# A change to a kernel

A Trainium2 kernel in Tile. Each change is traced through the code before it is run; then its result is given, and at the end why.

## The inputs

From the reference program:

~~~python
kernel_name = 'mk_gnn_preln_d1_gnn_r8_1a2732'
def setup_inputs(seed: int=0):
    np.random.seed(seed)
    _w = jnp.asarray
    def _rec_inputs():
        import jax
        import jax.numpy as jnp
        _gk = jax.random.key(seed)
        x = -0.0001394 + 0.9999 * jax.random.normal(jax.random.fold_in(_gk, 1), (6250, 768), jnp.float32)
        src = jax.random.randint(jax.random.fold_in(_gk, 2), (100000,), 0, 6250, jnp.int32)
        dst = jax.random.randint(jax.random.fold_in(_gk, 3), (100000,), 0, 6250, jnp.int32)
        _o = jnp.argsort(dst, stable=True)
        src = src[_o]
        dst = dst[_o]
        return (x, src, dst)
    x, src, dst = _rec_inputs()
    def _L0_gnn_setup():
        import jax, jax.numpy as jnp
        import numpy as np
        N = 6250
        E = 200000
        IN_DIM = 768
        HID = 256
        OUT_DIM = 768
        HEADS = 4
        NEG_SLOPE = 0.2
        def gat_conv(x, src, dst, W, a_src, a_dst, bias, heads):
            n = x.shape[0]
            h = (x @ W).reshape(n, heads, -1)
            alpha_s = (h * a_src[None]).sum(-1)
            alpha_d = (h * a_dst[None]).sum(-1)
            e = jax.nn.leaky_relu(alpha_s[src] + alpha_d[dst], NEG_SLOPE)
            m = jax.ops.segment_max(e, dst, num_segments=n)
            e = jnp.exp(e - m[dst])
            denom = jax.ops.segment_sum(e, dst, num_segments=n)
            alpha = e / (denom[dst] + 1e-16)
            out = jax.ops.segment_sum(h[src] * alpha[:, :, None], dst, num_segments=n)
            return out.reshape(n, -1) + bias
        key = jax.random.key(seed)
        ks = jax.random.split(key, 12)
        C1 = HID // HEADS
        x = jax.random.normal(ks[0], (N, IN_DIM), dtype=jnp.float32)
        edge_index = jax.random.randint(ks[1], (2, E), 0, N, dtype=jnp.int64)
        sc = lambda f: 1.0 / np.sqrt(f)
        W1 = jax.random.normal(ks[2], (IN_DIM, HEADS * C1), jnp.float32) * sc(IN_DIM)
        a_src1 = jax.random.normal(ks[3], (HEADS, C1), jnp.float32) * sc(C1)
        a_dst1 = jax.random.normal(ks[4], (HEADS, C1), jnp.float32) * sc(C1)
        b1 = jnp.zeros((HEADS * C1,), jnp.float32)
        W2 = jax.random.normal(ks[5], (HID, HID), jnp.float32) * sc(HID)
        a_src2 = jax.random.normal(ks[6], (1, HID), jnp.float32) * sc(HID)
        a_dst2 = jax.random.normal(ks[7], (1, HID), jnp.float32) * sc(HID)
        b2 = jnp.zeros((HID,), jnp.float32)
        Wm1 = jax.random.normal(ks[8], (HID, HID), jnp.float32) * sc(HID)
        bm1 = jnp.zeros((HID,), jnp.float32)
        Wm2 = jax.random.normal(ks[9], (HID, OUT_DIM), jnp.float32) * sc(HID)
        bm2 = jnp.zeros((OUT_DIM,), jnp.float32)
        return {'x': x, 'edge_index': edge_index, 'W1': W1, 'a_src1': a_src1, 'a_dst1': a_dst1, 'b1': b1, 'W2': W2, 'a_src2': a_src2, 'a_dst2': a_dst2, 'b2': b2, 'Wm1': Wm1, 'bm1': bm1, 'Wm2': Wm2, 'bm2': bm2}
    _L0_gnn_all = _L0_gnn_setup()
    _L0_gnn_in = {k: v for k, v in _L0_gnn_all.items() if k in ('W1', 'a_src1', 'a_dst1', 'b1', 'W2', 'a_src2', 'a_dst2', 'b2', 'Wm1', 'bm1', 'Wm2', 'bm2')}
    del _L0_gnn_all
    return {'x': x, 'src': src, 'dst': dst, 'L0_gnn_W1': _L0_gnn_in['W1'], 'L0_gnn_a_src1': _L0_gnn_in['a_src1'], 'L0_gnn_a_dst1': _L0_gnn_in['a_dst1'], 'L0_gnn_b1': _L0_gnn_in['b1'], 'L0_gnn_W2': _L0_gnn_in['W2'], 'L0_gnn_a_src2': _L0_gnn_in['a_src2'], 'L0_gnn_a_dst2': _L0_gnn_in['a_dst2'], 'L0_gnn_b2': _L0_gnn_in['b2'], 'L0_gnn_Wm1': _L0_gnn_in['Wm1'], 'L0_gnn_bm1': _L0_gnn_in['bm1'], 'L0_gnn_Wm2': _L0_gnn_in['Wm2'], 'L0_gnn_bm2': _L0_gnn_in['bm2']}
~~~

## The kernel

This version passes the check below. Parts that the changes do not touch are left out, as marked.

~~~python
from contextlib import ExitStack
from types import SimpleNamespace
import concourse.bass as bass
import concourse.tile as tile
from concourse import mybir
from concourse.bass import ds
from concourse.masks import make_identity
from concourse._compat import with_exitstack
F32 = mybir.dt.float32
BF16 = mybir.dt.bfloat16
I32 = mybir.dt.int32
U8 = mybir.dt.uint8
AF = mybir.ActivationFunctionType
ALU = mybir.AluOpType
AX = mybir.AxisListType
P = 128
N = 6250
E = 100000
IN_DIM = 768
HID = 256
OUT_DIM = 768
SLOPE = 0.2
EPS = 1e-5
BIG = 1e30
NT = -(-N // P)
NQ = 4 * NT
TPG = 4
NG = NQ
LEAD = 2 * P
EP = NG * TPG * P
NET = NG * TPG
FIRST = LEAD // P
LAST = -(-(LEAD + E) // P)
NU = NG // 2
AHEAD = 8
BY_ROWS = {"sync": (5, 32)}
SLACK = 7
PAD_DST = 1 << 20
LIMIT = 20.0
TPC = 8
CH = P * TPC
NCH = EP // CH
PAIR = 2 * P
SINGLE = {}
for name_, (rows_, _) in BY_ROWS.items():
    steps_ = -(-PAIR // rows_)
    SINGLE[name_] = range(steps_ + SLACK, NET // 2, steps_)
SINGLES = [k for r in SINGLE.values() for k in r]
# ... lines 49 to 71 left out
):
    nc = tc.nc
    KI = IN_DIM // P
    KH = HID // P
    def pool(name, bufs, **kw):
        return ctx.enter_context(tc.tile_pool(name=name, bufs=bufs, **kw))
# ... lines 78 to 80 left out
    ps = edges_stack.enter_context(tc.tile_pool(name="ps", bufs=2, space=bass.MemoryType.PSUM))
    def bcast(src, n, off=0):
        return bass.AP(tensor=src.tensor, offset=src.offset + off, ap=[[0, P], [1, n]])
    ident = const.tile([P, P], F32, name="ident")
    make_identity(nc, ident)
    iota = const.tile([P, P], F32, name="iota")
    nc.gpsimd.iota(iota, pattern=[[1, P]], base=0, channel_multiplier=0,
                   allow_small_or_imprecise_dtypes=True)
    pidx = const.tile([P, 1], F32, name="pidx")
    nc.gpsimd.iota(pidx, pattern=[[0, 1]], base=0, channel_multiplier=1,
                   allow_small_or_imprecise_dtypes=True)
    wbase = const.tile([P, NG, TPG], F32, name="wbase")
    nc.gpsimd.iota(wbase, pattern=[[32, NG], [0, TPG]], base=-64, channel_multiplier=0,
                   allow_small_or_imprecise_dtypes=True)
    iota_ps = ps.tile([P, P], F32, name="iota_ps", bufs=1)
    nc.vector.tensor_copy(iota_ps, iota)
    eps_c = const.tile([P, 1], F32, name="eps_c")
    nc.vector.memset(eps_c, EPS)
    idle = const.tile([P, 4 * P], BF16, name="idle")
    nc.vector.memset(idle, 0.0)
    ones_c = const.tile([P, 1], F32, name="ones_c")
    nc.vector.memset(ones_c, 1.0)
    keep = const.tile([P, 4], F32, name="keep")
# ... lines 104 to 106 left out
    src_i = const.tile([P, NET], I32, name="src_i")
    dst_f = const.tile([P, NET], F32, name="dst_f")
    dcol = const.tile([P, NET], F32, name="dcol")
    place_d = {layer: dram.tile([len(SINGLES), PAIR], I32, name=f"place_d{layer}") for layer in (1, 2)}
    dmod_d = dram.tile([NCH, CH], BF16, name="dmod_d")
    flags = const.tile([P, 4], F32, name="flags")
    heads = {1: 4, 2: 1}
    RW = {1: 4 * (HID // 4 + 1), 2: HID + 2}
    TW = {1: RW[1] + 4, 2: RW[2]}
    table, sd = {}, {}
    for layer, H in heads.items():
        table[layer] = dram.tile([NT * P, TW[layer]], F32, name=f"table{layer}")
        sd[layer] = const.tile([P, NT, 2 * H], F32, name=f"sd{layer}")
    def with_scores(ps, wp, W, WT, A, K, H, name):
        loaded = weights_in(wp, WT, A, K, H, name)
        w = wp.tile([P, K, HID + 2 * H], F32, name=name)
        nc.sync.dma_start(w[:, :, :HID], W.rearrange("(k p) f -> p k f", p=P))
        scores_in(ps, w, *loaded, K, H)
        return w
    def weights_in(wp, WT, A, K, H, name):
        a = wp.tile([P, KH, 2 * H], F32, name=f"{name}a")
        nc.scalar.dma_start(a, A.rearrange("(j p) h -> p j h", p=P))
        wt = wp.tile([P, KH, K * P], F32, name=f"{name}T")
        nc.sync.dma_start(wt, WT.rearrange("(j p) f -> p j f", p=P))
        return wt, a
    def scores_in(ps, w, wt, a, K, H):
        nc.vector.tensor_copy(w[:, :, HID:], scores(ps, wt, a, K, H))
    def scores(ps, wt, a, K, H):
        p = ps.tile([P, K, 2 * H], F32, name="aps", tag="e")
        for k in range(K):
            for j in range(KH):
                nc.tensor.matmul(p[:, k], wt[:, j, k * P:(k + 1) * P], a[:, j],
                                 start=(j == 0), stop=(j == KH - 1))
        return p
    def in_parts(eng, parts, f, a, b):
        eng.tensor_copy(parts[0], f)
        eng.tensor_sub(a, f, parts[0])
        eng.tensor_copy(parts[1], a)
        eng.tensor_sub(b, a, parts[1])
        eng.tensor_copy(parts[2], b)
    def runs(n):
        return [(a, b) for a, b in ((0, n // 16 * 16), (n // 16 * 16, n)) if a < b]
    def load_x(xp, i):
        n = min(P, N - i * P)
        t = xp.tile([P, IN_DIM], F32, name="xt", tag="xt")
        if n < P:
            nc.vector.memset(t, 0.0)
        for a, b in runs(n):
            nc.sync.dma_start(t[a:b], x[i * P + a:i * P + b])
        return t, n
    def heads_row(row):
        return row[:, :RW[1]].rearrange("p (h c) -> p h c", h=4)
    def edge_places(ones):
        dst_i = ones.tile([P, NET], I32, name="dst_i")
        dri = ones.tile([NCH, CH], I32, name="dri")
        for to, of in ((dst_i, dst_cols), (dri, dst_rows), (src_i, src_cols)):
# ... lines 163 to 165 left out
        for layer in bT:
# ... lines 167 to 169 left out
        b = ones.tile([P, OUT_DIM // P], F32, name="b")
# ... lines 171 to 173 left out
        drm = ones.tile([NCH, CH], BF16, name="drm")
# ... lines 175 to 183 left out
        some = ones.tile([n, PAIR], I32, name="some")
        at = 0
# ... lines 186 to 190 left out
        for layer in (1, 2):
# ... lines 192 to 195 left out
        bp = ones.tile([P, 3, OUT_DIM // P], BF16, name="bp")
        rest = ones.tile([P, 2, OUT_DIM // P], F32, name="brest")
# ... lines 198 to 201 left out
    bT = {layer: const.tile([P, KH], F32, name=f"bT{layer}") for layer in (1, 2)}
    gp = edges_stack.enter_context(tc.tile_pool(name="gathered", bufs=AHEAD + 2))
    rowsp = edges_stack.enter_context(tc.tile_pool(name="rows", bufs=3))
    maskp = edges_stack.enter_context(tc.tile_pool(name="masks", bufs=6))
    keptp = edges_stack.enter_context(tc.tile_pool(name="kept", bufs=1))
    kept = [keptp.tile([P, TW[1]], F32, name=f"kept{t}") for t in range(NT)]
    bm2_d = dram.tile([3, OUT_DIM], BF16, name="bm2_d")
    mask_d = dram.tile([NU * P, 8 * P], BF16, name="mask_d")
    edges_stack.enter_context(tc.manual_schedule())
    with tc.tile_pool(name="w1p", bufs=1) as wp, tc.tile_pool(name="x1", bufs=6) as xp, \
            tc.tile_pool(name="wk1", bufs=3) as wk, tc.tile_pool(name="once", bufs=1) as ones:
        xs, xTs, means, cents, rs = {}, {}, {}, {}, {}
        def fetch_x(i):
            xs[i], _ = load_x(xp, i)
        def fetch_xT(i):
            xTs[i] = xp.tile([P, KI, P], F32, name="xTt")
            nc.sync.dma_start(xTs[i], xT[i].rearrange("p (k n) -> p k n", k=KI))
        def moments(i):
            xt = xs.pop(i)
            stats = wk.tile([P, 2, nc.vector.BN_STATS_DIM], F32, name="stats")
            for j in range(2):
                nc.vector.bn_stats(stats[:, j], xt[:, j * 384:(j + 1) * 384])
            mv = wk.tile([P, 2], F32, name="mv")
            nc.vector.bn_aggr(mv, stats)
            std = wk.tile([P, 1], F32, name="std")
            nc.scalar.activation(std, mv[:, 1:2], AF.Sqrt, bias=eps_c)
            rstd = wk.tile([P, 1], F32, name="rstd", bufs=4)
            means[i] = mv, std, rstd
        def spread_means(i):
            mv, std, rstd = means[i]
            nc.vector.reciprocal(rstd, std)
            m_ps = ps.tile([P, P], F32, name="mean_ps", tag="n")
            nc.tensor.transpose(m_ps, mv[:, 0:1].to_broadcast([P, P]), ident)
            means[i] = m_ps, rstd
        def centre(i):
            m_ps, rstd = means.pop(i)
            c = wk.tile([P, KI, P], F32, name="cent", bufs=2)
            nc.vector.tensor_sub(c, xTs.pop(i), m_ps.unsqueeze(1).to_broadcast([P, KI, P]))
            r = wk.tile([P, KI, P], F32, name="r", bufs=2)
            nc.scalar.activation(r, c, AF.Relu)
            rs[i] = r, rstd
        def features1(i):
            r, rstd = rs.pop(i)
            h_ps = ps.tile([P, HID], F32, name="h_ps", tag="o", bufs=3)
            for k in range(KI):
                if (i, k) == (1, 2):
                    spread_means(2)
                nc.tensor.matmul(h_ps, r[:, k], w1[:, k], start=(k == 0), stop=(k == KI - 1))
            return h_ps, rstd
        def keep1(i, h_ps, rstd):
# ... lines 252 to 254 left out
            ha = wk.tile([P, 8, HID // 4], F32, name="ha", bufs=2)
# ... lines 256 to 259 left out
            else:
                nc.gpsimd.tensor_tensor(four, of, a1b, ALU.mult)
                for n in (HID // 8, HID // 16):
                    hb = wk.tile([P, 8, n], F32, name=f"ha{n}", bufs=2 if n > 16 else 4)
# ... lines 264 to 266 left out
        def scores1(i):
            nc.vector.tensor_reduce(sd[1][:, i], halves.pop(i), AX.X, ALU.add)
            nc.scalar.activation(kept[i][:, RW[1]:], sd[1][:, i, :4], AF.Copy)
        def store1(i):
            nc.sync.dma_start(table[1][i * P:(i + 1) * P], kept[i])
# ... lines 272 to 274 left out
        warm_ps = ps.tile([P, 4 * P], F32, name="warm_ps", tag="o", bufs=3)
        def warm(n):
            for _ in range(n):
                nc.tensor.matmul(warm_ps, idle[:, :P], idle, start=True, stop=True)
# ... lines 279 to 282 left out
        w1 = wp.tile([P, KI, HID], F32, name="w1")
# ... lines 284 to 288 left out
        a1b = wp.tile([P, 2, 4, HID // 4], F32, name="a1b")
# ... lines 290 to 334 left out
    def prepare(wk, layer, H):
        s, d = sd[layer][:, :, :H], sd[layer][:, :, H:]
        rho = wk.tile([P, NT, H], F32, name="rho")
        nc.scalar.activation(rho, d, AF.Exp, scale=SLOPE - 1.0)
        parts = wk.tile([P, NT, H, 3], BF16, name="parts")
        nc.vector.tensor_copy(parts[:, :, :, 0], rho)
        r1 = wk.tile([P, NT, H], F32, name="r1")
        nc.vector.tensor_sub(r1, rho, parts[:, :, :, 0])
        nc.vector.tensor_copy(parts[:, :, :, 1], r1)
        r2 = wk.tile([P, NT, H], F32, name="r2")
        nc.vector.tensor_sub(r2, r1, parts[:, :, :, 1])
        nc.vector.tensor_copy(parts[:, :, :, 2], r2)
        win = wk.tile([P, NG + 4, 3 * H], BF16, name="win")
        pv = parts.rearrange("p n h k -> p n (h k)").unsqueeze(2)
        for q in range(4):
            r = slice(32 * q, 32 * q + 32)
            to = win[r, q:q + NG].rearrange("p (n j) k -> p n j k", j=4)
            of = pv[r].to_broadcast([32, NT, 4, 3 * H])
            if q % 2:
                nc.scalar.activation(to, of, AF.Copy)
            else:
                nc.vector.tensor_copy(to, of)
        nc.vector.memset(win[64:96, 0:2], 0.0)
        nc.vector.memset(win[96:128, 0:3], 0.0)
        nc.vector.memset(win[0:32, NG:NG + 4], 0.0)
        e1 = wk.tile([P, NT, H], F32, name="e1")
        nc.scalar.activation(e1, s, AF.Exp)
        e2 = wk.tile([P, NT, H], F32, name="e2")
        nc.scalar.activation(e2, s, AF.Exp, scale=SLOPE)
        v = wk.tile([P, NT, H], F32, name="v")
        nc.vector.tensor_mul(v, e2, rho)
        own = wk.tile([P, NT, H], F32, name="own")
        nc.vector.tensor_max(own, v, e1)
        nc.vector.tensor_reduce(flags[:, layer - 1:layer], sd[layer].rearrange("p n k -> p (n k)"),
                                AX.X, ALU.max, apply_absolute_value=True)
        return SimpleNamespace(win=win, own=own)
    drow, mask = {}, {}
    def fetch_rows(r):
        if r < NET // 16:
            drow[r] = rowsp.tile([P, 16 * P], BF16, name="drow")
            nc.sync.dma_start(drow[r], bcast(dmod_d, 16 * P, r * 16 * P))
    def fetch_mask(u):
        if u < NU:
            mask[u] = maskp.tile([P, 8 * P], BF16, name="mask")
            nc.sync.dma_start(mask[u], mask_d[u * P:(u + 1) * P])
    def layer_edges(layer, H, node, pre, matched):
        C = HID // H
        with tc.tile_pool(name=f"eg{layer}", bufs=4) as eg, \
                tc.tile_pool(name=f"hw{layer}", bufs=8) as hwp, \
                tc.tile_pool(name=f"sum{layer}", bufs=4) as sums, \
                tc.tile_pool(name=f"sm{layer}", bufs=4) as sm:
            G, hot, e_ps, o_ps, single = {}, {}, {}, {}, {}
            def tiles(g):
                return range(max(TPG * g, FIRST) - TPG * g, min(TPG * g + TPG, LAST) - TPG * g)
            def gather(g):
                if not 0 <= g < NG:
                    return
                G[g] = gp.tile([P, TPG, max(TW.values())], F32, name="G")[:, :, :TW[layer]]
                for t in tiles(g):
                    k = TPG * g + t
                    if k // 2 in SINGLES:
                        continue
                    nc.gpsimd.indirect_dma_start(
                        out=G[g][:, t], out_offset=None, in_=table[layer],
                        in_offset=bass.IndirectOffsetOnAxis(ap=src_i[:, k:k + 1], axis=0))
            def fetch_singles(name):
                eng = getattr(nc, name)
                step, regs = BY_ROWS[name]
                W = 4 * TW[layer]
                of = table[layer].bitcast(U8).rearrange("n w -> (n w)").unsqueeze(0)
                def fetch_places(k):
                    t = eg.tile([1, PAIR], I32, name=f"place_{name}", bufs=2)
                    j = SINGLES.index(k)
                    nc.sync.dma_start(t, place_d[layer][j:j + 1])
                    return t
                places = [fetch_places(k) for k in SINGLE[name][:1]]
                for k, after in zip(SINGLE[name], [*SINGLE[name][1:], None]):
                    if after is not None:
                        places.append(fetch_places(after))
                    place = places.pop(0)
                    single[k] = eg.tile([P, 2, TW[layer]], F32, name=f"single_{name}", bufs=2)
# ... lines 416 to 427 left out
            def both(u):
                return tiles(2 * u)[0], TPG + tiles(2 * u + 1)[-1] + 1
            def make_mask(u):
                if not 0 <= u < NU:
                    return
                if layer == 2:
                    return fetch_mask(u + 1)
                a, b = (t * P for t in both(u))
                mask[u] = maskp.tile([P, 8 * P], BF16, name="mask")
                if u == 0:
                    nc.vector.memset(mask[u][:, :a], 0.0)
                at = u % 2 * 8 * P
                nc.vector.tensor_scalar(mask[u][:, a:b], drow[u // 2][:, at + a:at + b], pidx, None,
                                        ALU.is_equal)
                nc.sync.dma_start(mask_d[u * P:(u + 1) * P], mask[u])
            def make_hot(g):
                if layer == 2 or not 0 <= g < NG:
                    return
                T = tiles(g)
                k, n = TPG * g + T[0], len(T)
                hot[g] = eg.tile([P, TPG, P], F32, name="hot")
                nc.vector.tensor_tensor(
                    hot[g][:, T[0]:T[0] + n], iota_ps.unsqueeze(1).to_broadcast([P, n, P]),
                    dcol[:, k:k + n].unsqueeze(2).to_broadcast([P, n, P]), ALU.is_equal)
            def ranges(t):
                for u in (2 * t, 2 * t + 1):
                    a, b = both(u)
                    yield u, u % 2 * 8, a, b
            def meet(t):
                if t >= NT:
                    return
                e_ps[t] = ps.tile([P, 16, 6 * H], F32, name="e_ps", tag="e")
                for u, at, a, b in ranges(t):
                    m = mask.pop(u)
                    for k in range(a, b):
                        nc.tensor.matmul(e_ps[t][:, at + k, :3 * H], m[:, k * P:(k + 1) * P],
                                         pre.win[:, 2 * u + k // TPG + 1], start=True, stop=True)
            def join(t):
                if t >= NT:
                    return
                (_, _, a, _), (_, at, _, b) = ranges(t)
                T = slice(a, at + b)
                nc.vector.tensor_reduce(
                    e_ps[t][:, T, 3 * H:4 * H],
                    e_ps[t][:, T, :3 * H].rearrange("p t (h k) -> p t h k", k=3), AX.X, ALU.add)
            def pair(g, p):
                if 2 * p not in tiles(g):
                    return
                T = slice(2 * p, 2 * p + 2)
                Gp = single.pop(TPG // 2 * g + p, None)
                if Gp is None:
                    Gp = G[g][:, T]
                sc = Gp[:, :, RW[1]:] if layer == 1 else Gp[:, :, HID:HID + 1]
                e1 = sm.tile([P, 2, H], F32, name="e1")
                nc.scalar.activation(e1, sc, AF.Exp)
                e2 = sm.tile([P, 2, H], F32, name="e2")
                nc.scalar.activation(e2, sc, AF.Exp, scale=SLOPE)
                at = TPG * (g % 4) + 2 * p
                rho, v, w = (e_ps[g // 4][:, at:at + 2, k * H:(k + 1) * H] for k in range(3, 6))
                nc.vector.tensor_mul(v, e2, rho)
                if layer == 2:
                    w = sm.tile([P, 2, H], F32, name="w")
                    nc.vector.tensor_max(w, v, e1)
                    hw = hwp.tile([P, 2, P], F32, name="hw")
                    for t in range(2):
                        k = TPG * g + 2 * p + t
                        nc.vector.tensor_scalar(hw[:, t], iota_ps, dcol[:, k:k + 1], w[:, t],
                                                ALU.is_equal, ALU.mult)
                else:
                    nc.vector.tensor_max(w, v, e1)
                    hw = hwp.tile([P, 2, H, C + 1], F32, name="hw")
                    nc.vector.tensor_mul(
                        hw, Gp[:, :, :RW[1]].rearrange("p t (h c) -> p t h c", h=H),
                        w.unsqueeze(3).to_broadcast([P, 2, H, C + 1]))
                if g not in o_ps:
                    o_ps[g] = ps.tile([P, RW[layer]], F32, name="o_ps", tag="o", bufs=3)
                for t in range(2):
                    k = 2 * p + t
                    if layer == 2:
                        l, r = hw[:, t], Gp[:, t]
                    else:
                        l, r = hot[g][:, k], hw[:, t].rearrange("p h c -> p (h c)")
                    nc.tensor.matmul(o_ps[g], l, r[:, :RW[layer]], start=(k == tiles(g)[0]),
                                     stop=(k == TPG - 1))
            done, run, late = {}, {}, []
            def gather_up(g):
                if not 0 <= g < NG:
                    return
                acc = sums.tile([P, RW[layer]], F32, name="acc")
                last = g == NG - 1
                if g == 0:
                    nc.vector.tensor_copy(acc, o_ps.pop(g))
                else:
                    k = (g + 1) % 4
                    nc.vector.scalar_tensor_tensor(acc, run[0], ones_c if last else keep[:, k:k + 1],
                                                   o_ps.pop(g), ALU.mult, ALU.add)
                run[0] = acc
                t, q = divmod(g - 2, 4)
                if last:
                    late.append(node.steps(t, acc))
                elif 0 <= t < NT - 1:
                    if q == 0:
                        done[t] = sums.tile([P, RW[layer]], F32, name="sum", bufs=3)
                    r = slice(32 * q, 32 * q + 32)
                    nc.scalar.activation(done[t][r], acc[r], AF.Copy)
                    if q == 3:
                        late.append(node.steps(t, done.pop(t)))
            def advance(g):
                for _ in range(1 if g < NG - 4 else 2):
                    for step in list(late):
                        if next(step, 0) == 0:
                            late.remove(step)
            if layer == 1:
                for r in range(4):
# ... lines 542 to 550 left out
            for g in range(NG):
                t, j = divmod(g, 4)
                gather(g + AHEAD)
                pair(g, 0)
                advance(g)
                for f in by_rows:
                    next(f, None)
                make_hot(g + 1)
                if j == 0:
# ... lines 560 to 562 left out
                    meet(t + 1)
                elif j == 2:
                    node.ahead(t)
                else:
                    make_mask((g + 7) // 2)
                pair(g, 1)
                advance(g)
                for f in by_rows:
                    next(f, None)
                if j == 3:
                    join(t + 1)
                if g < NG - 3:
                    gather_up(g - 2)
                else:
                    if g == NG - 3:
                        gather_up(g - 2)
                    gather_up(g - 1)
                G.pop(g)
                hot.pop(g, None)
                if layer == 1 and g == NG - 3:
                    for k in range(5):
                        fetch_mask(k)
            gather_up(NG - 1)
            while late:
                advance(NG)
    def turn(o, p):
        for j in range(KH):
            nc.tensor.transpose(p[:, j], o[:, j * P:(j + 1) * P], ident)
    def straighten(wk, layer, p):
        rT = wk.tile([P, KH, P], F32, name="rT")
        for j in range(KH):
            nc.scalar.activation(rT[:, j], p[:, j], AF.Relu, bias=bT[layer][:, j:j + 1])
        return rT
    with tc.tile_pool(name="w2p", bufs=1) as wp, tc.tile_pool(name="wk2", bufs=2) as wk:
        w2 = []
        class Node1:
            mine = {}
            def prefetch(self, t):
                pass
            def ahead(self, t):
                C = HID // 4
                self.mine[t] = wk.tile([P, 4, C + 1], F32, name="mine")
                nc.vector.tensor_mul(self.mine[t], heads_row(kept[t]),
                                     pre1.own[:, t].unsqueeze(2).to_broadcast([P, 4, C + 1]))
            def steps(self, t, sum_):
                C = HID // 4
                all_ = wk.tile([P, 4, C + 1], F32, name="all_")
                nc.vector.tensor_add(all_, self.mine.pop(t), sum_.rearrange("p (h c) -> p h c", h=4))
                rden = wk.tile([P, 4], F32, name="rden")
                nc.vector.reciprocal(rden, all_[:, :, C])
                o = wk.tile([P, HID], F32, name="o")
                nc.vector.tensor_mul(o.rearrange("p (h c) -> p h c", h=4), all_[:, :, :C],
                                     rden.unsqueeze(2).to_broadcast([P, 4, C]))
                p = ps.tile([P, KH, P], F32, name="tp", tag="n")
                turn(o, p)
                for _ in range(4):
                    yield 1
                rT = straighten(wk, 1, p)
                h_ps = ps.tile([P, HID + 2], F32, name="h_ps", tag="n")
                for k in range(KH):
                    nc.tensor.matmul(h_ps, rT[:, k], w2[0][:, k], start=(k == 0), stop=(k == KH - 1))
                for _ in range(4):
                    yield 1
                row = kept[t][:, :TW[2]]
                nc.scalar.activation(row[:, :HID + 1], h_ps[:, :HID + 1], AF.Copy)
                nc.vector.memset(row[:, HID + 1:], 1.0)
                nc.sync.dma_start(table[2][t * P:(t + 1) * P], row)
                nc.scalar.activation(sd[2][:, t], h_ps[:, HID:], AF.Copy)
        with tc.tile_pool(name="pre1", bufs=1) as pre:
            pre1 = prepare(pre, 1, 4)
            layer_edges(1, 4, Node1(), pre1,
                        lambda: w2.append(with_scores(ps, wp, W2, W2T, A2, KH, 1, "w2")))
    with tc.tile_pool(name="wmp", bufs=1) as wp, tc.tile_pool(name="x3", bufs=4) as xp, \
            tc.tile_pool(name="wk3", bufs=2) as wk, tc.tile_pool(name="pre2", bufs=1) as pre:
        wm1 = wp.tile([P, KH, HID], F32, name="wm1")
        wm2 = wp.tile([P, KH, OUT_DIM], F32, name="wm2")
        bm1c = wp.tile([P, KH], F32, name="bm1c")
        bm2r = wp.tile([3, OUT_DIM], BF16, name="bm2r")
        ones_r = wp.tile([3, P], BF16, name="ones_r")
        half = OUT_DIM // 2
        pre2 = SimpleNamespace()
        bad_i = const.tile([1, 1], I32, name="bad_i")
        def matched():
            vars(pre2).update(vars(prepare(pre, 2, 1)))
            nc.scalar.dma_start(wm1, Wm1.rearrange("(k p) f -> p k f", p=P))
            nc.scalar.dma_start(wm2, Wm2.rearrange("(k p) f -> p k f", p=P))
            with nc.allow_non_contiguous_dma(reason="256 numbers"):
                nc.scalar.dma_start(bm1c, bm1.rearrange("(k p) -> p k", p=P))
            nc.scalar.dma_start(bm2r, bm2_d)
            nc.vector.memset(ones_r, 1.0)
        def hold(ok):
            bad = ok.tile([P, 4], F32, name="bad")
            rel = ok.tile([P, NET], F32, name="rel")
            nc.vector.tensor_sub(rel, dst_f, wbase.rearrange("p g t -> p (g t)"))
            nc.vector.tensor_reduce(flags[:, 2:3], rel, AX.X, ALU.min)
            far = ok.tile([P, NET], F32, name="far")
            nc.vector.tensor_scalar(far, dst_f, float(N), -float(PAD_DST), ALU.is_ge, ALU.mult)
            rel2 = ok.tile([P, NET], F32, name="rel2")
            nc.vector.tensor_add(rel2, rel, far)
            nc.vector.tensor_reduce(flags[:, 3:4], rel2, AX.X, ALU.max)
            nc.vector.tensor_scalar(bad[:, 0:2], flags[:, 0:2], LIMIT, None, ALU.is_gt)
            nc.vector.tensor_scalar(bad[:, 2:3], flags[:, 2:3], 0.0, None, ALU.is_lt)
            nc.vector.tensor_scalar(bad[:, 3:4], flags[:, 3:4], float(P), None, ALU.is_ge)
            n_ps = ps.tile([1, 4], F32, name="n_ps", tag="n")
            nc.tensor.matmul(n_ps, ones_c, bad, start=True, stop=True)
            n_sb = ok.tile([1, 1], F32, name="n_sb")
            nc.vector.tensor_reduce(n_sb, n_ps, AX.X, ALU.add)
            nc.vector.tensor_scalar(bad_i, n_sb, 1.0, None, ALU.min)
        class Node2:
            xs = {}
            def prefetch(self, t):
                for i in (t - 1, t) if t == NT - 1 else (t - 1,) if t else ():
                    n = min(P, N - i * P)
                    self.xs[i] = xp.tile([P, IN_DIM], F32, name="xt", tag="xt"), n
                    for a, b in runs(n):
                        nc.sync.dma_start(self.xs[i][0][a:b], x[i * P + a:i * P + b])
                if t == 3:
                    with tc.tile_pool(name="ok", bufs=1) as ok:
                        hold(ok)
                if t == 6:
                    pre2.is_bad = nc.values_load(bad_i, min_val=0, max_val=1)
            def ahead(self, t):
                pass
            def steps(self, t, sum_):
                n = min(P, N - t * P)
                all_ = wk.tile([P, RW[2]], F32, name="all_")
                nc.vector.scalar_tensor_tensor(all_, kept[t][:, :RW[2]], pre2.own[:, t], sum_,
                                               ALU.mult, ALU.add)
                rden = wk.tile([P, 1], F32, name="rden")
                nc.vector.reciprocal(rden, all_[:, HID + 1:])
                yield 1
                o = wk.tile([P, HID], F32, name="o")
                nc.scalar.activation(o, all_[:, :HID], AF.Copy, scale=rden)
                p, m_ps = ps.tile([P, 2, KH, P], F32, name="tp", tag="n").rearrange("p s k n -> s p k n")
                turn(o, p)
                for _ in range(3):
                    yield 1
                rT = straighten(wk, 2, p)
                for j in range(KH):
                    for k in range(KH):
                        nc.tensor.matmul(m_ps[:, j], wm1[:, k, j * P:(j + 1) * P], rT[:, k],
                                         start=(k == 0), stop=(k == KH - 1))
                for _ in range(3):
                    yield 1
                mT = wk.tile([P, KH, P], F32, name="mT")
                for j in range(KH):
                    nc.scalar.activation(mT[:, j], m_ps[:, j], AF.Relu, bias=bm1c[:, j:j + 1])
                xt, n = self.xs.pop(t)
                y = wk.tile([P, 2, half], F32, name="y")
                for s in range(2):
                    if s == 0 or t == NT - 1:
                        y_ps = ps.tile([P, half], F32, name="y_ps", tag="n")
                    nc.tensor.matmul(y_ps, ones_r, bm2r[:, s * half:(s + 1) * half],
                                     start=True, stop=False)
                    for j in range(KH):
                        nc.tensor.matmul(y_ps, mT[:, j], wm2[:, j, s * half:(s + 1) * half],
                                         start=False, stop=(j == KH - 1))
                    for _ in range(3):
                        yield 1
                    nc.vector.tensor_add(y[:n, s], y_ps[:n], xt[:n, s * half:(s + 1) * half])
                    if t == NT - 1:
                        for a, b in runs(n):
                            nc.sync.dma_start(out[t * P + a:t * P + b, s * half:(s + 1) * half],
                                              y[a:b, s])
                if t < NT - 1:
                    nc.sync.dma_start(out[t * P:t * P + n], y[:n].rearrange("p s f -> p (s f)"))
# ... lines 729 to 732 left out
def general(ctx, tc, v):
    nc = tc.nc
    KH = HID // P
    const, dram, bcast, ident, sd, table = (
        v[k] for k in ("const", "dram", "bcast", "ident", "sd", "table"))
    NTP = NT + 1
    RWG = 4 * (HID // 4 + 1)
    with ExitStack() as own:
        def pool(name, bufs, **kw):
            return own.enter_context(tc.tile_pool(name=name, bufs=bufs, **kw))
        keepp = pool("gen", 1)
        sm = pool("gsm", 1)
        wk = pool("gwk", 1)
        ps = pool("gps", 2, space=bass.MemoryType.PSUM)
        gdram = pool("gdram", 1, space=bass.MemoryType.DRAM)
        pidx = keepp.tile([P, 2], F32, name="gpidx")
        nc.gpsimd.iota(pidx, pattern=[[P, 2]], base=0, channel_multiplier=1,
                       allow_small_or_imprecise_dtypes=True)
        iota2 = keepp.tile([P, 2 * P], F32, name="giota2")
        nc.gpsimd.iota(iota2, pattern=[[1, 2 * P]], base=0, channel_multiplier=0,
                       allow_small_or_imprecise_dtypes=True)
        first = keepp.tile([P, NTP], F32, name="gfirst")
        nc.gpsimd.iota(first, pattern=[[P, NTP]], base=0, channel_multiplier=0,
                       allow_small_or_imprecise_dtypes=True)
        dstf_d = gdram.tile([NCH, CH], F32, name="dstf_d")
        ends = keepp.tile([P, 2], F32, name="ends")
        with tc.tile_pool(name="gonce", bufs=1) as ones:
            dri = ones.tile([NCH, CH], I32, name="gdri")
            nc.sync.dma_start(dri, v["dst_rows"])
            drf = ones.tile([NCH, CH], F32, name="gdrf")
# ... lines 763 to 765 left out
            far = ones.tile([NCH, CH], F32, name="gfar")
            nc.vector.tensor_scalar(far, drf, float(N), -float(PAD_DST), ALU.is_ge, ALU.mult)
            real = ones.tile([NCH, CH], F32, name="greal")
            nc.vector.tensor_add(real, drf, far)
            nc.vector.tensor_reduce(ends[:NCH, 1:2], real, AX.X, ALU.max)
        ends_i = keepp.tile([P, 2], I32, name="ends_i")
        nc.vector.tensor_copy(ends_i[:NCH], ends[:NCH])
        ends_t = keepp.tile([P, 2], I32, name="ends_t")
        nc.vector.tensor_scalar(ends_t[:NCH], ends_i[:NCH], 7, None, ALU.arith_shift_right)
        lohi_d = gdram.tile([NCH, 2], I32, name="lohi_d")
        nc.sync.dma_start(lohi_d, ends_t[:NCH])
        lohi = keepp.tile([1, NCH, 2], I32, name="lohi")
        nc.sync.dma_start(lohi, bass.AP(tensor=lohi_d.tensor, offset=lohi_d.offset,
                                        ap=[[0, 1], [2, NCH], [1, 2]]))
        acc = keepp.tile([P, NTP, RWG], F32, name="gacc")
        nc.gpsimd.memset(acc[:, NT], 0.0)
        st = keepp.tile([P, NTP, 2, 4], F32, name="gst")
        nc.gpsimd.memset(st[:, NT], 0.0)
        def keep_nodes(layer, H, i):
            C = HID // H
            if layer == 1:
                nc.sync.dma_start(acc[:, i], table[1][i * P:(i + 1) * P, :RWG])
            else:
                nc.sync.dma_start(acc[:, i, :HID], table[2][i * P:(i + 1) * P, :HID])
                nc.vector.memset(acc[:, i, HID:HID + 1], 1.0)
            nc.vector.tensor_copy(st[:, i, :, :H], sd[layer][:, i].rearrange("p (k h) -> p k h", k=2))
        def chunk(layer, H, c, b):
            C = HID // H
            idx = sm.tile([P, TPC], I32, name="idx")
            nc.sync.dma_start(idx, v["src_cols"][:, ds(c * TPC, TPC)])
            di = sm.tile([P, TPC], I32, name="di")
            nc.sync.dma_start(di, v["dst_cols"][:, ds(c * TPC, TPC)])
            df = sm.tile([P, TPC], F32, name="df")
            nc.vector.tensor_copy(df, di)
            TWl = v["TW"][layer]
            G = wk.tile([P, TPC, TWl], F32, name="G", tag="G")
# ... lines 802 to 806 left out
            s_in = sm.tile([P, H, TPC], F32, name="s_in")
            nc.scalar.activation(s_in, sc.rearrange("p t h -> p h t"), AF.Copy)
            s_ps = ps.tile([P, P], F32, name="s_ps", tag="tp")
            nc.tensor.transpose(s_ps[:H * TPC], s_in.rearrange("p h t -> p (h t)"), ident)
            s_sb = sm.tile([H * TPC, P], F32, name="s_sb")
            nc.scalar.activation(s_sb, s_ps[:H * TPC], AF.Copy)
            s_d = gdram.tile([H * TPC, P], F32, name="s_d", tag=f"s_d{layer}")
            nc.sync.dma_start(s_d, s_sb)
            drow = wk.tile([P, CH], F32, name="drow", tag="drow")
            nc.scalar.dma_start(drow, bcast(dstf_d[ds(c, 1)], CH))
            base = sm.tile([P, 1], F32, name="base")
            nc.vector.tensor_copy(base, first[:, ds(b, 1)])
            nid = sm.tile([P, 2], F32, name="nid")
            nc.vector.tensor_scalar(nid, pidx, base, None, ALU.add)
            drel = sm.tile([P, TPC], F32, name="drel")
            nc.vector.tensor_scalar(drel, df, base, None, ALU.subtract)
            mask = wk.tile([P, 2, CH], F32, name="mask", tag="mask")
            pen = wk.tile([P, 2, CH], BF16, name="pen", tag="pen")
# ... lines 825 to 827 left out
            hot = wk.tile([P, TPC, 2 * P], F32, name="hot", tag="hot")
            for t in range(TPC):
                nc.vector.tensor_scalar(hot[:, t], iota2, drel[:, t:t + 1], None, ALU.is_equal)
            top = sm.tile([P, 2, H], F32, name="top")
            junk = wk.tile([P, CH], F32, name="junk", tag="junk")
            for h in range(H):
                S = wk.tile([P, CH], F32, name="S", tag="S")
# ... lines 835 to 839 left out
            was = sm.tile([P, 2, 2, H], F32, name="was")
            nc.vector.tensor_copy(was, st[:, ds(b, 2), :, :H])
            new = sm.tile([P, 2, H], F32, name="new")
            nc.vector.tensor_max(new, was[:, :, 0], top)
            both = sm.tile([P, 2, 2, H], F32, name="both")
            nc.vector.tensor_add(both[:, :, 0], was[:, :, 0], was[:, :, 1])
            nc.vector.tensor_add(both[:, :, 1], new, was[:, :, 1])
            m = sm.tile([P, 2, 3, H], F32, name="m")
# ... lines 848 to 852 left out
            fall = sm.tile([P, 2, H], F32, name="fall")
            nc.vector.tensor_sub(fall, m[:, :, 0], m[:, :, 1])
            fade = sm.tile([P, 2, H], F32, name="fade")
            nc.scalar.activation(fade, fall, AF.Exp)
            e_ps = ps.tile([P, TPC, 2, H], F32, name="e_ps", tag="mm")
# ... lines 858 to 861 left out
            z = sm.tile([P, TPC, H], F32, name="z")
            nc.vector.tensor_add(z, sc, e_ps[:, :, 1])
            l = sm.tile([P, TPC, H], F32, name="l")
            nc.vector.scalar_tensor_tensor(l, z, SLOPE, z, ALU.mult, ALU.max)
            d = sm.tile([P, TPC, H], F32, name="d")
            nc.vector.tensor_sub(d, l, e_ps[:, :, 0])
            dn = sm.tile([P, TPC, H], F32, name="dn")
            nc.vector.tensor_scalar(dn, d, 0.0, None, ALU.min)
            wt = sm.tile([P, TPC, H], F32, name="wt")
            nc.scalar.activation(wt, dn, AF.Exp)
            hw = wk.tile([P, TPC, H, C + 1], F32, name="hw", tag="hw")
# ... lines 873 to 878 left out
            kept = wk.tile([P, 2, RWG], F32, name="kept", tag="kept")
# ... lines 880 to 883 left out
            for w in range(2):
                o_ps = ps.tile([P, RWG], F32, name="o_ps", tag="o")
# ... lines 886 to 891 left out
        def edges(layer, H):
            with tc.For_i(0, NCH) as c:
                lo = nc.values_load(lohi[:, ds(c, 1), 0], min_val=0, max_val=NT - 1)
                hi = nc.values_load(lohi[:, ds(c, 1), 1], min_val=0, max_val=NT - 1)
                with tc.For_i(lo, hi + 1, 2) as b_any:
                    chunk(layer, H, c, nc.s_assert_within(b_any, 0, NT - 1))
        def turned(layer, H, i):
            C = HID // H
            av = acc[:, i, :H * (C + 1)].rearrange("p (h c) -> p h c", h=H)
            den = sm.tile([P, H], F32, name="den")
            nc.vector.tensor_scalar(den, av[:, :, C], 1e-16, None, ALU.add)
            rden = sm.tile([P, H], F32, name="rden")
            nc.vector.reciprocal(rden, den)
            o = wk.tile([P, HID], F32, name="o")
            nc.vector.tensor_mul(o.rearrange("p (h c) -> p h c", h=H), av[:, :, :C],
                                 rden.unsqueeze(2).to_broadcast([P, H, C]))
            p = ps.tile([P, KH, P], F32, name="tp", tag="tp")
            for j in range(KH):
                nc.tensor.transpose(p[:, j], o[:, j * P:(j + 1) * P], ident)
            rT = wk.tile([P, KH, P], F32, name="rT")
# ... lines 912 to 918 left out
        for i in range(NT):
            rT = turned(1, 4, i)
            h_ps = ps.tile([P, HID + 2], F32, name="h_ps", tag="mm")
            for k in range(KH):
                nc.tensor.matmul(h_ps, rT[:, k], w2[:, k], start=(k == 0), stop=(k == KH - 1))
            row = wk.tile([P, v["TW"][2]], F32, name="row2")
# ... lines 925 to 931 left out
        wm1 = keepp.tile([P, KH, HID], F32, name="gwm1")
        nc.sync.dma_start(wm1, v["Wm1"].rearrange("(k p) f -> p k f", p=P))
        wm2 = keepp.tile([P, KH, OUT_DIM], F32, name="gwm2")
        nc.sync.dma_start(wm2, v["Wm2"].rearrange("(k p) f -> p k f", p=P))
        bm1c = keepp.tile([P, KH], F32, name="gbm1c")
        with nc.allow_non_contiguous_dma(reason="256 numbers"):
            nc.sync.dma_start(bm1c, v["bm1"].rearrange("(k p) -> p k", p=P))
        bm2b = keepp.tile([P, OUT_DIM], F32, name="gbm2b")
        nc.sync.dma_start(bm2b, bcast(v["bm2"], OUT_DIM))
        half = OUT_DIM // 2
        for i in range(NT):
# ... lines 943 to 945 left out
            m_ps = ps.tile([P, KH, P], F32, name="m_ps", tag="mm")
# ... lines 947 to 950 left out
            mT = wk.tile([P, KH, P], F32, name="mT")
            for j in range(KH):
                nc.scalar.activation(mT[:, j], m_ps[:, j], AF.Relu, bias=bm1c[:, j:j + 1])
            y = wk.tile([P, 2, half], F32, name="y")
            for s in range(2):
                y_ps = ps.tile([P, half], F32, name="y_ps", tag="e")
# ... lines 957 to 961 left out
def kernel(**inputs):
# ... lines 963 to 969 left out
    def by_head(*vectors):
        H, C = vectors[0].shape
        a = np.zeros((H * C, len(vectors) * H), np.float32)
        for k, vec in enumerate(vectors):
            for h in range(H):
                a[h * C:(h + 1) * C, k * H + h] = vec[h]
        return a
# ... lines 977 to 993 left out
    args = [nc.dram_tensor(name, a.shape, mybir.dt.from_np(a.dtype), kind="ExternalInput").ap()
            for name, a in arrays.items()]
    args.append(nc.dram_tensor("out_0", (N, OUT_DIM), F32, kind="ExternalOutput").ap())
# ... lines 997 to 1001 left out
~~~

## The check

Each version is built for the chip and then run in the instruction-level simulator with its race detector on. The run must end, and the outputs must be finite and agree with the reference within bounds. A version can fail by a data race, a semaphore race, a deadlock, NaN or inf, wrong values, a read of memory that it has not written, or a refusal by the build. The simulator fills memory that was never written with NaN and refuses most reads of bytes that still belong to an earlier tile. Tile gives a tile its slot at its first write; tiles of one tag take their slots in the order in which the code first writes them, while other ready work may be reordered; a deadlock over slots is found when the kernel is built.

## Change 1, to the kernel above

~~~diff
--- before.py
+++ after.py
@@ -369,6 +369,12 @@
                                 AX.X, ALU.max, apply_absolute_value=True)
         return SimpleNamespace(win=win, own=own)
     drow, mask = {}, {}
+    at_end = []
+    def rest(n):
+        k = 0
+        while k < (1 if at_end else n):
+            k += 1
+            yield 1
     def fetch_rows(r):
         if r < NET // 16:
             drow[r] = rowsp.tile([P, 16 * P], BF16, name="drow")
@@ -509,7 +515,11 @@
                         l, r = hot[g][:, k], hw[:, t].rearrange("p h c -> p (h c)")
                     nc.tensor.matmul(o_ps[g], l, r[:, :RW[layer]], start=(k == tiles(g)[0]),
                                      stop=(k == TPG - 1))
-            done, run, late = {}, {}, []
+            def stay_warm(n):
+                if layer == 1:
+                    for _ in range(n):
+                        nc.tensor.matmul(idle_ps[0], idle[:, :P], idle, start=True, stop=True)
+            done, run, late, idle_ps = {}, {}, [], []
             def gather_up(g):
                 if not 0 <= g < NG:
                     return
@@ -533,7 +543,7 @@
                     if q == 3:
                         late.append(node.steps(t, done.pop(t)))
             def advance(g):
-                for _ in range(1 if g < NG - 4 else 2):
+                for _ in range(2 if NG - 4 <= g < NG - 2 else 1):
                     for step in list(late):
                         if next(step, 0) == 0:
                             late.remove(step)
@@ -550,8 +560,12 @@
             join(0)
             for g in range(NG):
                 t, j = divmod(g, 4)
+                if g == NG - 2:
+                    at_end.append(g)
                 gather(g + AHEAD)
                 pair(g, 0)
+                if g >= NG - 2:
+                    gather_up(g - 1)
                 advance(g)
                 for f in by_rows:
                     next(f, None)
@@ -565,26 +579,33 @@
                     node.ahead(t)
                 else:
                     make_mask((g + 7) // 2)
+                if g == NG - 3:
+                    idle_ps.append(ps.tile([P, 4 * P], F32, name="idle_ps", tag="e"))
+                if g >= NG - 3:
+                    stay_warm(3)
                 pair(g, 1)
                 advance(g)
                 for f in by_rows:
                     next(f, None)
                 if j == 3:
                     join(t + 1)
-                if g < NG - 3:
+                if g < NG - 2:
                     gather_up(g - 2)
-                else:
-                    if g == NG - 3:
-                        gather_up(g - 2)
+                if g == NG - 3:
                     gather_up(g - 1)
+                if NG - 3 <= g < NG - 1:
+                    stay_warm(3)
                 G.pop(g)
                 hot.pop(g, None)
                 if layer == 1 and g == NG - 3:
                     for k in range(5):
                         fetch_mask(k)
             gather_up(NG - 1)
+            advance(NG)
+            stay_warm(4)
             while late:
                 advance(NG)
+            at_end.clear()
     def turn(o, p):
         for j in range(KH):
             nc.tensor.transpose(p[:, j], o[:, j * P:(j + 1) * P], ident)
@@ -615,14 +636,12 @@
                                      rden.unsqueeze(2).to_broadcast([P, 4, C]))
                 p = ps.tile([P, KH, P], F32, name="tp", tag="n")
                 turn(o, p)
-                for _ in range(4):
-                    yield 1
+                yield from rest(4)
                 rT = straighten(wk, 1, p)
                 h_ps = ps.tile([P, HID + 2], F32, name="h_ps", tag="n")
                 for k in range(KH):
                     nc.tensor.matmul(h_ps, rT[:, k], w2[0][:, k], start=(k == 0), stop=(k == KH - 1))
-                for _ in range(4):
-                    yield 1
+                yield from rest(4)
                 row = kept[t][:, :TW[2]]
                 nc.scalar.activation(row[:, :HID + 1], h_ps[:, :HID + 1], AF.Copy)
                 nc.vector.memset(row[:, HID + 1:], 1.0)
@@ -668,6 +687,11 @@
             n_sb = ok.tile([1, 1], F32, name="n_sb")
             nc.vector.tensor_reduce(n_sb, n_ps, AX.X, ALU.add)
             nc.vector.tensor_scalar(bad_i, n_sb, 1.0, None, ALU.min)
+        def start_y(s, y_ps=None):
+            if y_ps is None:
+                y_ps = ps.tile([P, half], F32, name="y_ps", tag="n")
+            nc.tensor.matmul(y_ps, ones_r, bm2r[:, s * half:(s + 1) * half], start=True, stop=False)
+            return y_ps
         class Node2:
             xs = {}
             def prefetch(self, t):
@@ -695,30 +719,32 @@
                 nc.scalar.activation(o, all_[:, :HID], AF.Copy, scale=rden)
                 p, m_ps = ps.tile([P, 2, KH, P], F32, name="tp", tag="n").rearrange("p s k n -> s p k n")
                 turn(o, p)
-                for _ in range(3):
-                    yield 1
+                last = t == NT - 1
+                if last:
+                    y_pss = [start_y(s) for s in range(2)]
+                yield from rest(3)
                 rT = straighten(wk, 2, p)
                 for j in range(KH):
                     for k in range(KH):
                         nc.tensor.matmul(m_ps[:, j], wm1[:, k, j * P:(j + 1) * P], rT[:, k],
                                          start=(k == 0), stop=(k == KH - 1))
-                for _ in range(3):
-                    yield 1
+                yield from rest(3)
                 mT = wk.tile([P, KH, P], F32, name="mT")
                 for j in range(KH):
                     nc.scalar.activation(mT[:, j], m_ps[:, j], AF.Relu, bias=bm1c[:, j:j + 1])
                 xt, n = self.xs.pop(t)
                 y = wk.tile([P, 2, half], F32, name="y")
                 for s in range(2):
-                    if s == 0 or t == NT - 1:
-                        y_ps = ps.tile([P, half], F32, name="y_ps", tag="n")
-                    nc.tensor.matmul(y_ps, ones_r, bm2r[:, s * half:(s + 1) * half],
-                                     start=True, stop=False)
+                    if last:
+                        y_ps = y_pss[s]
+                    elif s == 0:
+                        y_ps = start_y(s)
+                    else:
+                        start_y(s, y_ps)
                     for j in range(KH):
                         nc.tensor.matmul(y_ps, mT[:, j], wm2[:, j, s * half:(s + 1) * half],
                                          start=False, stop=(j == KH - 1))
-                    for _ in range(3):
-                        yield 1
+                    yield from rest(3)
                     nc.vector.tensor_add(y[:n, s], y_ps[:n], xt[:n, s * half:(s + 1) * half])
                     if t == NT - 1:
                         for a, b in runs(n):
~~~

### Trace

1. The hunks in order.
   - `at_end` and `rest(n)`: Python state and a generator that shortens the yields. No memory.
   - `stay_warm(n)`: layer-1 matmuls of `idle` into `idle_ps[0]`, PSUM tag "e".
   - `advance`: two rounds only for g = NG-4 and NG-3.
   - Loop head: `at_end.append(g)` at g = NG-2, and `gather_up(g - 1)` after `pair(g, 0)` for g >= NG-2. These touch tag "o" and pool `sums`.
   - `idle_ps` is made at g = NG-3 with tag "e", and `stay_warm` calls are added. The late `gather_up` calls are rearranged, and the tail gains `advance(NG)` and `at_end.clear()`.
   - Node1: `yield from rest(4)`, which moves the tag "n" tiles in time.
   - `start_y`: makes a `y_ps` of [128, 384] F32, tag "n", and opens its group with the bias matmul.
   - Node2: for the last t, both `y_ps` tiles are started right after `turn(o, p)`. The yields become `rest(3)`.

2. Constants. NT = ceil(6250/128) = 49 and NG = 196, so NG-4, NG-3, NG-2 and NG-1 are 192, 193, 194 and 195. FIRST = 2, and LAST = ceil(100256/128) = 784 = NET, so the last groups have all four tiles.

3. PSUM banks. Pool `ps` is opened with `bufs=2`. `iota_ps` has bufs=1, tag "e" has 2, tag "n" has 2 and tag "o" has 3. That makes 8 banks, and the Trainium skill (PSUM) gives 8 banks per partition. `idle_ps` is [128, 512] F32, 2048 bytes, exactly one bank and no larger than the bank already reserved for "e". No growth, so the build has no space to refuse.

4. Does each `gather_up` still run once and in order?
   - For g < 194 the call is `gather_up(g - 2)`, reaching 191 at g = 193. The same trip then does `gather_up(192)`.
   - g = 194 does 193 and g = 195 does 194, both after `pair(g, 0)`. After the loop comes 195.
   - `o_ps[193]` got its last matmul in `pair(193, 1)`, before `gather_up(193)`. `o_ps[194]` is complete before g = 195.
   - At most `o_ps[193]` and `o_ps[194]` are open together, within 3 slots. The `run[0]` chain keeps its order. The index trace closes this.

5. Does `idle_ps` take a live "e" slot?
   - At g = 193, `e_ps[48]` is live until g = 195. `e_ps[47]` was last used at g = 191, and `meet(49)` returns on `if t >= NT`.
   - `idle_ps` therefore gets the slot of `e_ps[47]`.
   - Its matmuls write one bank on one engine with `start=True`, and nothing reads them. Layer 2's next "e" tiles need `e_ps[48]` and `idle_ps` released, and neither has later accesses.
   - `idle` was set by `nc.vector.memset(idle, 0.0)`. BF16 operands into an F32 PSUM output are legal.
   - In layer 2 `stay_warm` does nothing, so that `idle_ps` is never written and takes no slot.

6. Does `rest` clash with another name? `edge_places` assigns its own local `rest = ones.tile(...)`, so the outer function is not overwritten. `rest` reads `at_end` at each resumption, so a generator already under way shortens from g = 194. `at_end.clear()` runs before layer 2. Closed.

7. Layer-1 tag "n" with the shorter rests. Number the advances a1 to a4 for g = 192, a5 to a8 for g = 193, a9 and a10 for g = 194, a11 and a12 for g = 195.
   - `steps(46)` is appended by `gather_up(189)` at g = 191. `tp` is written at a1, `h_ps` at a5, and the row is read out at a9.
   - `steps(47)` is appended by `gather_up(193)` before a9. It writes `tp` at a9 after `steps(46)` finishes in the same round, because `list(late)` keeps the order. Then `h_ps` comes at a10, after `straighten` has read `tp`, and the row at a11.
   - `steps(48)` comes after the loop. Never more than two "n" tiles are needed at once. Closed.

8. Layer 2, `steps(46)`: rden at a1, `tp` at a2, `m_ps` matmuls at a5, `mT` and `y_ps` at a8. Then a9 adds s = 0 and reuses the same `y_ps` through `start_y(s, y_ps)`, and a10 finishes. Two slots at most: `tp` ends at a8 with the `mT` activations, before `y_ps` ends.

9. Layer 2, `steps(47)`: rden at a9, `tp` at a10 after `steps(46)` has ended, `m_ps` at a11, `mT` and `y_ps` at a12. After the loop, a13 does the s = 0 add and the s = 1 matmuls, and a14 does the last add. `tp`(47) is free from a12 and `y_ps`(47) from a14. This also fits in two slots.

10. Layer 2, `steps(48)`, appended by `gather_up(195)`. a13 reaches its first yield. a14, after `steps(47)` ends, runs:
   - `p, m_ps = ps.tile([P, 2, KH, P], ... tag="n")`, then `turn(o, p)`. This first write takes one of the two "n" slots. The tile is 2 × 2 × 128 × 4 = 2048 bytes, one bank, and `p` and `m_ps` are its two halves.
   - `y_pss = [start_y(s) for s in range(2)]`. `start_y(0)` calls `ps.tile([P, half], F32, name="y_ps", tag="n")` and writes it, taking the other slot once `y_ps`(47) is read.
   - `start_y(1)` makes a third "n" tile and writes it immediately.
   Which slot can the third one have?

11. The candidates are `tp`(48) and `y_pss[0]`.
   - `tp`(48) is still to be read by `straighten(wk, 2, p)`, written by `nc.tensor.matmul(m_ps[:, j], ...)` and read by `nc.scalar.activation(mT[:, j], m_ps[:, j], ...)`. All of these are traced after the two `start_y` calls.
   - `y_pss[0]` is accumulated and read by `tensor_add` later still, and needs `mT` first.
   - Neither call passes `bufs`, so the pool's 2 applies. The "o" and "e" slots belong to other tags.

12. Could the scheduler move the `start_y(1)` matmul behind the `m_ps` matmuls? The whole edge phase lies under `edges_stack.enter_context(tc.manual_schedule())`, and the code interleaves its work by hand with generators, which points to issue in the written order. Then the Tensor engine reaches the `start_y(1)` matmul before the `m_ps` matmuls. It waits for the release of `tp`(48), which needs the `mT` activations. Those need the `m_ps` matmuls, queued behind the waiting matmul on the same engine. In that written order nothing passes the waiting one. The cycle is closed.

13. The replaced code differed exactly here. It made the second `y_ps` inside the `s` loop, after the `mT` activations, when `tp`(48) could be released. Two slots sufficed then, whereas the new order needs three.

14. Other new effects of the early start: `ones_r` and `bm2r` were filled in `matched()` long before. Each `y_ps` has its own bank, so the opening `start=True` clears no bits of `m_ps`. The later matmuls with `start=False` would add correctly, so the arithmetic shows no wrong value.

15. Weighing: the `gather_up` order, "o", "e" and layer-1 "n" uses close. The one fault is three simultaneously live "n" tiles in two slots at t = 48 of layer 2. It does not depend on timing once the order is the written one, and would be met at build time. The remaining doubt is whether the manual schedule might let ready work pass. The forecast is a slot deadlock found by the build.

Verdict before the run: it deadlocks (chance of passing: 7 in 100).

### Result

The version deadlocked.

~~~text
DeadlockException: Deadlock detected!
Tile y_ps_33717 (needed by I-33718, InstMatmult from kernel.py::693) is waiting for a slot of tag 'n' of pool 'ps' (bufs=2); all of that tag's slots are held by tp_33712, y_ps_33715.
If the tiles on a line above must be live at the same time, raise bufs= for their tag or give some of them another tag.
  line 1023, in kernel: with tile.TileContext(nc) as tc:
~~~

## Trying a fix

Steps 10 to 12 found this: y_ps_33717 is the tile of start_y(1) in steps(48) of layer 2, I-33718 its bias matmul, y_ps_33715 the tile of start_y(0), and tp_33712 the tile that straighten and m_ps still need. A third slot must come from outside tag 'n'; tag 'e' is idle by then.

~~~diff
--- before.py
+++ after.py
@@ -690,5 +690,5 @@
         def start_y(s, y_ps=None):
             if y_ps is None:
-                y_ps = ps.tile([P, half], F32, name="y_ps", tag="n")
+                y_ps = ps.tile([P, half], F32, name="y_ps", tag="e" if s else "n")
             nc.tensor.matmul(y_ps, ones_r, bm2r[:, s * half:(s + 1) * half], start=True, stop=False)
             return y_ps
~~~

Only the last t calls start_y(1) without a tile, so only that tile moves to tag "e". Its 1536 bytes fit the bank already reserved. The last reader of e_ps[48] is traced in pair(195, 1), before steps(48), and idle_ps is never written in layer 2. Tag "n" then holds just tp and y_pss[0], and the total stays at 8 banks. The remaining risk is a hidden later fault in the new tail or an unprinted user of "e". Chance of passing: 90 in 100.

The patched version passed the check.

The run confirms that tag "n" was one slot short and that a slot of tag "e" is free at that point; it reached no other fault, and the patched version was not run on a chip. The patch cures the fault for the check. Both early bias matmuls stay, no bank is added, and no order is given up. Making the s = 1 tile after the `mT` activations would also free a slot, but drops its early start.

## Why change 1 failed

The deciding rule comes from the message and the check's text: a tile takes its slot at its first write, a tag has only its `bufs` slots, and a slot comes free only after its tile's last use. In the written order the first write of the third tile comes before the `m_ps` matmuls on the same engine, and `tp` is not released until those have run and been read. Before the change the second `y_ps` was made in the `s` loop, after the `mT` activations, so the release of `tp` needed no work written behind that request.

On a chip. The build stops while the instructions are being ordered, so no program exists and nothing reaches a chip.

The trace in hindsight. The forecast was right. Steps 10 to 12 decided it: the first two counted `tp` and two `y_ps` tiles against two slots, exactly the tiles in the message, and step 12 found the work that releases `tp` queued behind the waiting matmul.

Step 4 is false at "At most `o_ps[193]` and `o_ps[194]` are open together". At g = 193, `pair` has opened `o_ps[193]` before `gather_up(191)` and `gather_up(192)` run, so 191, 192 and 193 are open: three, which fills the three "o" slots but still fits.

Step 12 inferred from the name `manual_schedule` and the hand interleaving that issue follows the written order. The deadlock agrees with that: the later `m_ps` matmuls did not pass the waiting one. The patched version passed with both early starts kept, so in that order one slot outside tag "n" was enough.

To carry over. When a change starts a PSUM tile earlier in a manually scheduled kernel, list every tile of its tag from first write to last use at the new place, and compare the count with `bufs`. Check whether the release of a held slot needs work written after the new request.
